# A change to a kernel

A Trainium2 kernel in raw Bass. Each change is traced through the code before it is run; then its result is given, and at the end why.

## The inputs

From the reference program:

~~~python
kernel_name = 'mk_flamingo_gated_d4_seqx_r8_492d82'
~~~

The reference program's inputs, by name, type and shape:

~~~text
x: float32 [4, 512, 128]
ctx_1024: float32 [4, 77, 128]
mask_BxS2_bk0: bool [4, 77]
mask_BxS2_ff1: float32 [4, 77]
mask_Bx1xSxS2_ik1: int32 [4, 1, 512, 77]
g_xattn: float32 [4]
g_ffn: float32 [4]
L0_xattn_ln_x_g: float32 [128]
L0_xattn_ln_x_b: float32 [128]
L0_xattn_ln_l_g: float32 [128]
L0_xattn_ln_l_b: float32 [128]
L0_xattn_q_gamma: float32 [64]
L0_xattn_k_gamma: float32 [64]
L0_xattn_W_q: float32 [128, 128]
L0_xattn_W_kv: float32 [128, 256]
L0_xattn_W_out: float32 [128, 128]
L0_xattn_b_out: float32 [128]
L0_ffn_Wg: float32 [128, 8]
L0_ffn_bg: float32 [8]
L0_ffn_W0: float32 [8, 128, 512]
L0_ffn_b0: float32 [8, 512]
L0_ffn_W1: float32 [8, 128, 512]
L0_ffn_b1: float32 [8, 512]
L0_ffn_W2: float32 [8, 512, 128]
L0_ffn_b2: float32 [8, 128]
L1_xattn_Wq: float32 [128, 128]
L1_xattn_bq: float32 [128]
L1_xattn_Wk: float32 [128, 128]
L1_xattn_bk: float32 [128]
L1_xattn_Wv: float32 [128, 128]
L1_xattn_bv: float32 [128]
L1_xattn_Wo: float32 [128, 128]
L1_xattn_bo: float32 [128]
L1_ffn_router_w: float32 [128, 8]
L1_ffn_router_b: float32 [8]
L1_ffn_w1: float32 [8, 128, 512]
L1_ffn_b1: float32 [8, 512]
L1_ffn_w2: float32 [8, 512, 128]
L1_ffn_b2: float32 [8, 128]
L2_xattn_Wq: float32 [128, 128]
L2_xattn_bq: float32 [128]
L2_xattn_Wk: float32 [128, 128]
L2_xattn_bk: float32 [128]
L2_xattn_Wv: float32 [128, 128]
L2_xattn_bv: float32 [128]
L2_xattn_Wp: float32 [128, 128]
L2_xattn_bp: float32 [128]
L2_ffn_W_fc: float32 [512, 128]
L2_ffn_ln_w: float32 [512]
L2_ffn_ln_b: float32 [512]
L2_ffn_W_proj: float32 [128, 512]
L3_xattn_Wq: float32 [128, 128]
L3_xattn_bq: float32 [128]
L3_xattn_Wk: float32 [128, 128]
L3_xattn_bk: float32 [128]
L3_xattn_Wv: float32 [128, 128]
L3_xattn_bv: float32 [128]
L3_xattn_Wo: float32 [128, 128]
L3_xattn_bo: float32 [128]
L3_ffn_w_gate: float32 [352, 128]
L3_ffn_w_up: float32 [352, 128]
L3_ffn_w_down: float32 [128, 352]
~~~

## The kernel

This version passes the check below. Parts that the changes do not touch are left out, as marked.

~~~python
from contextlib import ExitStack
import numpy as np
import concourse.bass as bass
from concourse import mybir
F32 = mybir.dt.float32
U32 = mybir.dt.uint32
I32 = mybir.dt.int32
U8 = mybir.dt.uint8
BF16 = mybir.dt.bfloat16
ALU = mybir.AluOpType
ACT = mybir.ActivationFunctionType
AX = mybir.AxisListType
B, S, D = 4, 512, 128
CTX = 77
P = 128
TB = S // P
NT = B * TB
T = B * S
H0, DH0 = 2, 64
H, DH = 16, 8
# ... lines 21 to 25 left out
ROWS = H * CTX
RC = -(-ROWS // P)
HALF = H // 2
# ... lines 29 to 59 left out
def flamingo_kernel(nc, x_in, ctx_in, mask0_in, mask3_in, cols_in, rows_in, mats_in, hmask_in, vmask_in, wr_in,
                    e0_w0_in, e0_w1_in, e0_w2_in, e0_b0_in, e0_b1_in, e0_b2_in, e1_w1_in, e1_w2_in, e1_b2_in,
                    ids_in, fc_in, proj_in, gu_in, down_in, xs_rows, ys_rows, xn_rows, y_rows, out):
    with ExitStack() as ctx:
        def sb(name, shape, dt=F32):
# ... lines 65 to 67 left out
        ps = ctx.enter_context(nc.psum_tensor("ps", [P, 8, 512], F32))
# ... lines 69 to 99 left out
        bias1_f = bias1[:, :, :, :].rearrange("p b j k -> p b (j k)")
        cap3 = sb("cap3", [P, NT, CTX])
        resc = sb("resc", [P, 5, D])
        tg = sb("tg", [P, 8])
        tgs = sb("tgs", [P, 1])
# ... lines 105 to 140 left out
        before = sb("before", [P, TB + 1, E])
# ... lines 142 to 168 left out
        sc_sb = wb[:, 0:6, :].rearrange("p a b -> p (a b)")[:, 0:2 * ROWS].rearrange("p (t r) -> p t r", t=2)
        rT = wc[:, 0:5, :, :].rearrange("p a b c -> p (a b c)").rearrange("p (t c q) -> p t c q", t=2, c=RC)
        qT = sb("qT", [P, S])
        mx = sb("mx", [P, 2, H])
        rden = sb("rden", [P, H])
        osb = sb("osb", [P, TB, D])
        oT = sb("oT", [P, S])
# ... lines 176 to 194 left out
        def mat(name):
            return mats[:, MAT[name], :]
        ident = mat("ident")
        def bank(k, n=512, p=P):
            return ps[0:p, k, 0:n]
# ... lines 200 to 206 left out
        xn_ready, xT_ready, xnT_ready = sem("xn_ready"), sem("xT_ready"), sem("xnT_ready")
# ... lines 208 to 211 left out
        a0 = {n: sem("a0_" + n) for n in ["qkv", "qkvc", "ss", "rs", "qkn", "qkT", "qkTc", "s", "mx", "p", "pT",
# ... lines 213 to 219 left out
        att = [None] + [{n: sem(f"att{l}_" + n) for n in ["q", "qc", "s", "sb", "mx", "sub", "t", "p", "pv", "on",
# ... lines 221 to 229 left out
        def wait(eng, s, value):
            if isinstance(value, int) and value <= 0:
                return
            eng.wait_ge(s, value)
# ... lines 234 to 271 left out
        def after(s, b, last):
            return (s, b + 1) if not last else (s + 1, 0)
# ... lines 274 to 321 left out
        def _(pool):
            steps = Steps(pool, pool_step)
            def power(n, ready, done, count, at=0):
                wait(pool, ready, count)
                pool.tensor_tensor(rstd[:, at:at + n], ve[:, at:at + n], mhalf[:, at:at + n], ALU.pow)\
                    .then_inc(done, 1)
            def build_kbd(l, b):
                pool.tensor_tensor(kbd_h[:, bass.ds(b * H, H), :],
                                   kT[:, l - 1, b, :].unsqueeze(1).to_broadcast([P, H, CTX]),
                                   hmask[:, :].unsqueeze(2).to_broadcast([P, H, CTX]), ALU.mult)\
# ... lines 332 to 339 left out
            for b in range(B):
                ins = pool.tensor_copy(kbd_h[:, b * H:b * H + H, :],
                                       ctxT[:, b, :].unsqueeze(1).to_broadcast([P, H, CTX]))
# ... lines 343 to 352 left out
            def stage0(b, last):
                ln(*after(0, b, last))
# ... lines 355 to 358 left out
            def plain(s):
                over_batches(pool, steps, lambda b, last: ln(*after(s, b, last)))
            def attention(s, l):
                a = att[l]
                def shift(b, i):
                    if l == 2:
                        return
                    for hf in range(2):
                        pool.wait_ge(a["mx"], b * 2 * TB + (2 * i + hf + 1))
                        v = sc_sb[:, i % 2, hf * HALF * CTX:(hf + 1) * HALF * CTX].rearrange("p (h k) -> p h k", h=HALF)
                        m = mx[:, i % 2, hf * HALF:(hf + 1) * HALF]
# ... lines 370 to 387 stand in the diff
                else:
                    over_batches(pool, steps, body)
            pool.wait_ge(x1["zero"], 48)
            ln(1, 1)
            for b in range(B):
                if b + 2 < B:
                    ln(1, b + 2)
                pool.wait_ge(x0["at"], b + 1)
                for i in range(TB * b, TB * b + TB):
                    for k in range(TOP):
                        at = bass.IndirectOffsetOnAxis(ap=xs_at[:, i, k:k + 1], axis=0)
# ... lines 399 to 401 left out
            for j in range(NS):
                if j >= RING:
                    pool.wait_ge(x0["tx"], j - RING + 1)
                at = bass.IndirectOffsetOnAxis(ap=tile_at[:, j:j + 1], axis=0)
# ... lines 406 to 408 left out
            def back(b):
                wait(pool, x0["back"], b * (TB * TOP * 16))
                for i in range(b * TB, b * TB + TB):
                    for k in range(TOP):
                        at = bass.IndirectOffsetOnAxis(ap=ys_at[:, i, k:k + 1], axis=0)
                        pool.indirect_dma_start(y_back[:, i, k, :], None, ys_rows[:, :], at)\
                            .then_inc(x0["back"], 16)
            back(0)
# ... lines 417 to 421 left out
            def fetch(e):
                pool.wait_ge(x1["ix"], e + 1)
                wait(pool, x1["T"], e - 1)
                for j in range(SLOT_TILES):
                    at = bass.IndirectOffsetOnAxis(ap=slot_row[:, e, j:j + 1], axis=0)
# ... lines 427 to 430 left out
            for e in range(E):
# ... lines 432 to 434 left out
                wait(pool, x1["added"], e * SLOT_TILES * 16)
                for j in range(SLOT_TILES):
                    at = bass.IndirectOffsetOnAxis(ap=slot_row[:, e, j:j + 1], axis=0)
# ... lines 438 to 443 left out
            def stage5(b, last):
                hidden(b, 1)
                ln(*after(5, b, last))
# ... lines 447 to 456 left out
        def _(pe):
            def transpose_xn(s, b):
                pe.wait_ge(xn_ready, b + (s * B + 1))
                k = b + s * B
                if not (isinstance(k, int) and k == 0):
                    pe.wait_ge(xnT_ready, k)
                for i in range(TB):
                    src = xn0[:, bass.ds(b * TB + i, 1), :].rearrange("p a d -> p (a d)") if s == 1 else xn[:, i, :]
                    ins = pe.transpose(ps[:, 7, i * P:(i + 1) * P], src, ident)
                ins.then_inc(xT_ready, 1)
# ... lines 467 to 494 left out
            for b in range(B):
# ... lines 496 to 500 left out
                for c in range(RC):
                    h0 = FIRST_HEAD[c]
                    ins = pe.matmul(ps[:, 2 * b + c // 7, c % 7 * 72:c % 7 * 72 + 72],
                                    kbd[:, b * ROWS + c * P:b * ROWS + (c + 1) * P],
                                    mats[:, MAT["wv1"]:MAT["wv3"] + 1:4, h0 * DH:(h0 + WIN) * DH],
# ... lines 506 to 508 left out
            for b in range(B):
                ins = pe.transpose(ps[:, 0, b * CTX:(b + 1) * CTX], qkn[0:CTX, b, 0, :], ident[0:CTX, 0:CTX])
# ... lines 511 to 514 left out
            def att0(b, last):
                a = a0
                pe.wait_ge(a["qkn"], b + 1)
                for t in range(2):
                    for i in range(TB):
                        ins = pe.transpose(ps[:, 4 + t, i * P:(i + 1) * P], qkn[:, i, t, :], ident)
                    ins.then_inc(a["qkT"], 1)
                pe.wait_ge(a["qkTc"], b * 2 + 2)
                def scores(u):
                    i, h = u // 2, u % 2
                    if u >= 2:
                        pe.wait_ge(a["p"], b * 8 + (u - 1))
                    q = qT0[:, i * P:(i + 1) * P]
                    pe.matmul(ps[:, 2 * h, 512 - CTX:512], q,
                              kc0[:, h, bass.ds(b, 1), :].rearrange("p a k -> p (a k)"), start=True, stop=True)
                    pe.matmul(ps[:, 2 * h + 1, :], q, kT0[:, h, :], start=True, stop=True)\
                        .then_inc(a["s"], 1)
                def turn(u):
                    h = u % 2
                    pe.wait_ge(a["p"], b * 8 + (u + 1))
                    if u >= 1:
                        pe.wait_ge(a["pTv"], b * 8 + u)
                        pe.wait_ge(a["pTa"], b * 8 + u)
                    for c in range(TB):
                        pe.transpose(ps[:, 4, c * P:(c + 1) * P], p0[:, h, CTX + c * P:CTX + (c + 1) * P], ident)
                    pe.transpose(ps[0:CTX, 5, 0:P], p0[:, h, 0:CTX], ident).then_inc(a["pT"], 1)
                def values(u):
                    i, h = u // 2, u % 2
                    pe.wait_ge(a["pTv"], b * 8 + (u + 1))
                    pe.wait_ge(a["pTa"], b * 8 + (u + 1))
                    o = ps[:, 6, i * P + h * DH0:i * P + (h + 1) * DH0]
                    for c in range(TB):
                        pe.matmul(o, pT0[:, h, c, :],
                                  v0[:, bass.ds(b * TB + c, 1), h * DH0:(h + 1) * DH0].rearrange("p a d -> p (a d)"),
                                  start=(c == 0), stop=False)
                    pe.matmul(o, pT0[0:CTX, h, TB, :],
                              vc0[:, bass.ds(b, 1), h * DH0:(h + 1) * DH0].rearrange("p a d -> p (a d)"),
                              start=False, stop=True).then_inc(a["pv"], 1)
                scores(0)
                scores(1)
                for u in range(8):
                    turn(u)
                    if u + 2 < 8:
                        scores(u + 2)
                    if u == 3:
                        transpose_xn(*after(0, b, last))
                    if u >= 4 and not last:
                        if u == 4:
                            pe.wait_ge(xnT_ready, b + 2)
                        else:
# ... lines 565 to 580 stand in the diff
            pe.wait_ge(pre_act, 6)
            transpose_xn(0, 0)
            pe.wait_ge(xnT_ready, 1)
            for i in range(TB):
                qkv0(0, i, i)
            over(att0)
            def logits(m, b):
                for i in range(TB):
                    ins = pe.matmul(ps[:, 6, i * E:(i + 1) * E], xnT[:, i * P:(i + 1) * P], wr[:, m * E:(m + 1) * E],
                                    start=True, stop=True)
                ins.then_inc(router["logits"], 1)
            def route0(b, last):
                pe.wait_ge(xnT_ready, b + (B + 1))
# ... lines 594 to 597 left out
                pe.matmul(ps[:, 5, 0:TB * E], mat("lower"), gts[:, 0:TB * E], start=True, stop=False)
                pe.matmul(ps[:, 5, 0:TB * E], mat("ones"), before[:, 0:TB, :].rearrange("p i e -> p (i e)"),
# ... lines 600 to 604 left out
            pe.matmul(ps[:, 5, 0:E], mat("ones"), before[:, TB, :], start=True, stop=True).then_inc(x0["cnt"], 1)
            def turn_x(base, k):
                pe.wait_ge(x0_got[k % RING], base * (16 // RING) + (k // RING + 1) * 16)
                pe.transpose(ps[:, 5, 0:P], xt[:, k % RING, :], ident).then_inc(x0["tx"], 1)
            def up0(base, k):
                e = pe.value_load(tile_e[0:1, bass.ds(base + k, 1)], min_val=0, max_val=E - 1)
                pe.wait_ge(x0["txc"], base + (k + 1))
                pe.matmul(bank(k % 2), xtT[:, k % 2, :], wa[:, bass.ds(e, 1), :].rearrange("p a n -> p (a n)"),
                          start=True, stop=True)
                pe.matmul(bank(2 + k % 2), xtT[:, k % 2, :], wb[:, bass.ds(e, 1), :].rearrange("p a n -> p (a n)"),
                          start=True, stop=True).then_inc(x0["h"], 1)
            def turn_h(base, k):
                pe.wait_ge(x0["hm"], base + (k + 1))
                wait(pe, x0["htc"], base + k)
                for c in range(HC):
                    ins = pe.transpose(ps[:, 4, c * P:(c + 1) * P], hg[:, k % 2, c * P:(c + 1) * P], ident)
                ins.then_inc(x0["ht"], 1)
            def down0(base, k, more=None, last=False):
                e = pe.value_load(tile_e[0:1, bass.ds(base + k, 1)], min_val=0, max_val=E - 1)
                if last:
                    pe.wait_ge(x0["htc"], base + (k + 1))
                wait(pe, x0["ye"], base + (k - 1))
                if more is not None:
                    more(6 + k % 2)
                for c in range(HC):
                    ins = pe.matmul(ps[:, 6 + k % 2, 0:P], hmT[k % 2][:, c * P:(c + 1) * P],
                                    wc[:, bass.ds(e, 1), c, :].rearrange("p a d -> p (a d)"), start=(c == 0),
                                    stop=(c == HC - 1))
                ins.then_inc(x0["y"], 1)
            def magnitudes(k):
                pe.wait_ge(lw_dve, 1)
                pe.matmul(ps[:, k, P:P + 2], mat("ones"), small[:, 0, 0:2], start=True, stop=True)
            def ln_row(k):
                pe.wait_ge(lw_dve, 2)
                for c in range(HC):
                    pe.matmul(ps[:, k, 2 * P:3 * P], osb[:, c, :], projq[:, c, :], start=(c == 0), stop=(c == HC - 1))
# ... lines 641 to 662 left out
            for t in range(2):
                for c in range(3):
                    ins = pe.transpose(ps[:, 5 + t, c * P:(c + 1) * P],
                                       raw[:, 2 * HID + (3 * t + c) * D:2 * HID + (3 * t + c + 1) * D], ident)
            for c, (o, n) in enumerate(C3):
                ins = pe.transpose(ps[0:n, 4, c * P:(c + 1) * P], raw_down[:, o:o + n], ident)
# ... lines 669 to 671 left out
            def attention(s, l):
                a = att[l]
                def queries(b):
                    pe.wait_ge(xnT_ready, b + (s * B + 1))
                    pe.matmul(bank(7), mat(f"wq{l}"), xnT[:, :], start=True, stop=True).then_inc(a["q"], 1)
                def scores(b, i):
                    if i == 0:
                        pe.wait_ge(a["qc"], b + 1)
                        pe.wait_ge(kbd_ready, b + ((l - 1) * B + 1))
                    for hf in range(2):
                        u = 2 * i + hf
                        wait(pe, a["sb"], b * 8 + (u - 1))
                        for j in range(2):
                            ins = pe.matmul(ps[:, 2 * hf + j, 0:4 * CTX], qT[:, i * P:(i + 1) * P],
                                            kbd_h[:, bass.ds(b * H + (HALF * hf + 4 * j), 4), :]
                                            .rearrange("p h k -> p (h k)"), start=True, stop=True)
                        ins.then_inc(a["s"], 1)
                def turn(b, i):
# ... lines 690 to 699 stand in the diff
                                               sc_sb[:, i % 2, c * P:c * P + r], ident)
# ... lines 701 to 708 stand in the diff
                                        vaug_w[0:r, l - 1, bass.ds(b, 1), c * VW:(c + 1) * VW]
                                        .rearrange("p a w -> p (a w)"),
# ... lines 711 to 732 stand in the diff
                pe.wait_ge(xnT_ready, b + (3 * B + 1))
                logits(1, b)
                if not last:
                    transpose_xn(3, b + 1)
                pe.wait_ge(router["shifted"], b + (B + 1))
            over(route1)
            with pe.Fori(0, BITS // 2) as k:
                pe.wait_ge(tk_cnt, k + 1)
                pe.matmul(ps[:, 0, 0:3 * E], mat("ones"), small[:, 2, 0:3 * E], start=True, stop=True)\
                    .then_inc(tk_tot, 1)
            pe.wait_ge(tk_cnt, BITS // 2 + 1)
            pe.matmul(ps[:, 0, 0:E], mat("ones"), small[:, 2, 0:E], start=True, stop=True).then_inc(tk_tot, 1)
            def ranks(k, chosen):
                pe.matmul(ps[:, k, 0:NT * E], mat("lower"), chosen(0, NT * E), start=True, stop=False,
                          skip_group_check=True)
                for t in range(1, NT):
                    ins = pe.matmul(ps[:, k, t * E:NT * E], mat("ones"), chosen(0, (NT - t) * E), start=False,
# ... lines 750 to 761 left out
            def up1(e):
                pe.wait_ge(x1["Tc"], e + 1)
                wait(pe, x1["hr"], e - 1)
# ... lines 765 to 768 left out
            def down1(e):
                pe.wait_ge(x1["hr"], e + 1)
                wait(pe, x1["ys"], e - 1)
                for j in range(SLOT_TILES):
                    o = ps[:, 4 + e % 2, j * D:(j + 1) * D]
                    pe.matmul(o, mat("ones")[0:1, :], b2_row[:, e * D:(e + 1) * D], start=True, stop=False)
# ... lines 775 to 783 left out
            for e in range(E):
                pe.wait_ge(x1_got[e % 2], (e // 2 + 1) * SLOT_TILES * 16)
                wait(pe, x1["Tc"], e)
                for j in range(SLOT_TILES):
                    ins = pe.transpose(ps[:, 7, j * P:(j + 1) * P], xg[:, e * SLOT_TILES + j, :], ident)
# ... lines 789 to 798 left out
            def up2(b, i):
                if i == 0:
                    pe.wait_ge(xnT_ready, b + (5 * B + 1))
                wait(pe, f2["g"], b * TB + (i - 1))
# ... lines 803 to 828 left out
            def up3(b, i):
                if i == 0:
                    pe.wait_ge(xnT_ready, b + (7 * B + 1))
                wait(pe, f3["u"], b * TB + (i - 1))
# ... lines 833 to 859 left out
        def _(act):
# ... lines 861 to 868 left out
            def copy_xT(s, b):
                act.wait_ge(xT_ready, b + (s * B + 1))
                if s == 0:
                    act.activation(xnT[:, :], bank(7), ACT.Identity, bias=col("lnl_b"), scale=col("lnl_g"))\
                        .then_inc(xnT_ready, 1)
                else:
                    act.activation(xnT[:, :], bank(7), ACT.Copy).then_inc(xnT_ready, 1)
            def over(main):
                over_batches(act, None, main)
            act.wait_ge(ld_small, 8 * 16)
            act.activation(tg[:, :], row("g"), ACT.Tanh).then_inc(pre_act, 1)
            act.wait_ge(pre_pe, 1)
            act.activation(ctxT[:, :, :].rearrange("p b k -> p (b k)"), bank(1, B * CTX), ACT.Copy)\
                .then_inc(pre_act, 1)
            act.wait_ge(pre_pe, 3)
            act.activation(xnT[:, 0:B * CTX], bank(0, B * CTX), ACT.Identity, bias=col("lnx_b"), scale=col("lnx_g"))\
                .then_inc(pre_act, 1)
            act.wait_ge(pre_pe, 4)
            for l in (1, 2, 3):
                ins = act.activation(kT[:, l - 1, :, :].rearrange("p b k -> p (b k)"), bank(2 + l, B * CTX),
# ... lines 889 to 891 left out
            for b in range(B):
                v = ps[0:CTX, 6 + b // 2, b % 2 * 2 * D:(b % 2 + 1) * 2 * D]
                act.activation(qk[0:CTX, b, 0, :], v[:, 0:D], ACT.Copy)
                ins = act.activation(vc0[:, b, :], v[:, D:2 * D], ACT.Copy)
# ... lines 896 to 898 left out
            for h in range(H0):
                ins = act.activation(kc0[:, h, :, :].rearrange("p b k -> p (b k)"), bank(0, B * CTX), ACT.Copy,
                                     scale=kgam[:, 1 + h:2 + h])
            ins.then_inc(pre_act, 1)
            def copy_qkv(b, i, k):
                act.wait_ge(a0["qkv"], b * TB + (i + 1))
                act.activation(qk[:, i, :, :].rearrange("p a d -> p (a d)"), ps[:, k, 0:2 * D], ACT.Copy)
                act.activation(v0[:, bass.ds(b * TB + i, 1), :].rearrange("p a d -> p (a d)"), ps[:, k, 2 * D:3 * D],
                               ACT.Copy).then_inc(a0["qkvc"], 1)
            def att0(b, last):
                a = a0
                act.wait_ge(a["qkT"], b * 2 + 1)
                act.activation(qT0[:, :], bank(4), ACT.Copy).then_inc(a["qkTc"], 1)
                act.wait_ge(a["qkT"], b * 2 + 2)
                for h in range(H0):
                    ins = act.activation(kT0[:, h, :], bank(5), ACT.Copy, scale=kgam[:, 1 + h:2 + h])
                ins.then_inc(a["qkTc"], 1)
                def copy_ctx(u):
                    act.wait_ge(a["pT"], b * 8 + (u + 1))
                    if u >= 2:
                        act.wait_ge(a["pv"], b * 8 + (u - 1))
                    act.activation(pT0[0:CTX, u % 2, TB, :], ps[0:CTX, 5, 0:P], ACT.Copy).then_inc(a["pTa"], 1)
                for u in range(8):
                    act.wait_ge(a["mx"], b * 8 + (u + 1))
                    if u >= 2:
                        act.wait_ge(a["pT"], b * 8 + (u - 1))
                    s2 = ps[:, 2 * (u % 2):2 * (u % 2) + 2, :].rearrange("p a n -> p (a n)")[:, 512 - CTX:1024]
                    act.activation(p0[:, u % 2, :], s2, ACT.Exp, bias=nmax0[:, u:u + 1],
                                   accum_out=sum0[:, u:u + 1]).then_inc(a["p"], 1)
                    if u >= 1:
                        copy_ctx(u - 1)
                    if u == 4:
                        copy_xT(*after(0, b, last))
                    if u >= 5 and not last:
                        copy_qkv(b + 1, u - 5, 7)
# ... lines 934 to 943 stand in the diff
            over(att0)
            def route0(b, last):
                if not last:
                    copy_xT(1, b + 1)
                act.wait_ge(router["shifted"], b + 1)
                act.activation(small[:, 4, 0:TB], small[:, 3, 0:TB], ACT.Exp).then_inc(router["exp"], 1)
            over(route0)
            def copy_x(base, k):
                act.wait_ge(x0["tx"], base + (k + 1))
                act.activation(xtT[:, k % 2, :], ps[:, 5, 0:P], ACT.Copy).then_inc(x0["txc"], 1)
            def tile(base, k):
# ... lines 955 to 957 left out
                act.activation(hmT[k % 2][:, :], bank(4), ACT.Copy).then_inc(x0["htc"], 1)
# ... lines 959 to 964 left out
            for t in range(2):
                act.activation(guT[:, t, :], ps[:, 5 + t, 0:I3], ACT.Copy)
            for c, (o, n) in enumerate(C3):
                ins = act.activation(downT[0:n, c, :], ps[0:n, 4, c * P:(c + 1) * P], ACT.Copy)
            ins.then_inc(lw_act, 1)
            copy_xT(2, 0)
            def attention(s, l):
                a = att[l]
                scale = DH ** -0.5 if l == 3 else 1.0
                def queries(b):
# ... lines 975 to 982 stand in the diff
                        if g < 2:
                            ins = act.activation(rT[:, i % 2, 4 * g:4 * g + 4, :].rearrange("p c q -> p (c q)"),
                                                 bank(4 + n % 2), ACT.Exp, scale=scale)
                        else:
                            for c in (8, 9):
                                r = CHUNK_ROWS[c]
                                ins = act.activation(rT[0:r, i % 2, c, :], ps[0:r, 4 + n % 2, (c - 8) * P:(c - 7) * P],
# ... lines 990 to 1004 stand in the diff
                if not last:
                    copy_xT(3, b + 1)
                act.wait_ge(router["shifted"], b + (B + 1))
                act.activation(small[:, 4, 0:TB * E], small[:, 3, 0:TB * E], ACT.Exp).then_inc(router["exp"], 1)
            over(route1)
            for e in range(E):
                act.wait_ge(x1["T"], e + 1)
                wait(act, x1["h"], e - 1)
                act.activation(xgT[:, e % 2, :], bank(7, CAP), ACT.Copy).then_inc(x1["Tc"], 1)
                act.wait_ge(x1["h"], e + 1)
                wait(act, x1["y"], e - 1)
# ... lines 1016 to 1022 left out
            def gelu(b, i):
                act.wait_ge(f2["h"], b * TB + (i + 1))
                wait(act, f2["T"], b * TB + (i - 1))
                act.activation(gact[:, i % 2, :], bank(i % 2), ACT.Gelu).then_inc(f2["g"], 1)
            def ffn2(b, last):
                for i in range(TB):
# ... lines 1029 to 1031 left out
                    act.activation(hg[:, i % 2, :], bank(2 + i % 2), ACT.Copy).then_inc(f2["Tc"], 1)
                    if i + 2 < TB:
                        gelu(b, i + 2)
                    elif not last:
                        gelu(b + 1, i + 2 - TB)
                    if i == 1:
                        copy_xT(*after(5, b, last))
# ... lines 1039 to 1042 left out
            def tanh(b, i):
                act.wait_ge(f3["h"], b * TB + (i + 1))
                wait(act, f3["u"], b * TB + (i - 1))
                act.activation(th[:, i % 2, :], ps[:, 2 * (i % 2), 0:I3], ACT.Tanh, scale=0.5).then_inc(f3["t"], 1)
            def ffn3(b, last):
                for i in range(TB):
# ... lines 1049 to 1051 left out
                    act.activation(gact[:, i % 2, 0:2 * P], ps[:, 4 + i % 2, 0:2 * P], ACT.Copy)
                    n = C3[2][1]
                    act.activation(gact[0:n, i % 2, 2 * P:3 * P], ps[0:n, 4 + i % 2, 2 * P:3 * P], ACT.Copy)\
# ... lines 1055 to 1057 left out
                    elif not last:
# ... lines 1059 to 1065 left out
        def _(dve):
            steps = Steps(dve, dve_step)
            V = dve
            def stats(src, n_tiles, p=P, at=0):
                for i in range(n_tiles):
                    ins = V.bn_stats(st[0:p, i, :], src(i))
# ... lines 1072 to 1096 left out
            def ln_b(s, b):
                k = b + s * B
                V.wait_ge(ln_rstd, k + 1)
                wait(V, xT_ready, k)
                if s == 3:
                    wait(V, x1["rows"], b * 16)
                for i in range(TB):
                    dst = xn0[:, bass.ds(b * TB + i, 1), :].rearrange("p a d -> p (a d)") if s == 1 else xn[:, i, :]
# ... lines 1105 to 1122 left out
            def residual(b, y, gate, l):
                steps(V.scalar_tensor_tensor(out=xb(b), in0=y.rearrange("p (i d) -> p i d", i=TB), scalar=gate,
                                             in1=xb(b), op0=ALU.mult, op1=ALU.add))
                if l is not None:
                    steps(V.tensor_tensor(xb(b), xb(b), resc[:, l:l + 1, :].to_broadcast([P, TB, D]), ALU.add))
# ... lines 1128 to 1182 left out
            for b in range(B):
                V.wait_ge(pre_pe, 6 + b)
                for l in (1, 2, 3):
                    for c0, c1 in ((0, 7), (7, RC)):
                        n = c1 - c0
                        src = ps[:, 2 * b + c0 // 7, 0:n * 72].rearrange("p (c l w) -> p c l w", c=n, l=3)[:, :, l - 1, :]
# ... lines 1189 to 1206 left out
            def att0(b, last):
                a = a0
                def copy_p(u):
                    V.wait_ge(a["pT"], b * 8 + (u + 1))
                    if u >= 2:
                        V.wait_ge(a["pv"], b * 8 + (u - 1))
                    V.tensor_copy(pT0[:, u % 2, 0:TB, :].rearrange("p c q -> p (c q)"), bank(4)).then_inc(a["pTv"], 1)
                for u in range(8):
# ... lines 1215 to 1219 left out
                    V.tensor_reduce(nmax0[:, u:u + 1], s2, AX.X, ALU.max, negate=True).then_inc(a["mx"], 1)
# ... lines 1221 to 1231 left out
                V.wait_ge(a["pv"], b * 8 + 8)
                steps(V.reciprocal(rsum0[:, :], sum0[:, :]))
                V.tensor_tensor(osb[:, :, :].rearrange("p i (h d) -> p (i h) d", h=H0),
                                bank(6).rearrange("p (n d) -> p n d", d=DH0),
                                rsum0[:, :].unsqueeze(2).to_broadcast([P, TB * H0, DH0]), ALU.mult).then_inc(a["on"], 1)
# ... lines 1237 to 1255 left out
            def route0(b):
# ... lines 1257 to 1281 left out
                V.sem_inc(x0["sel"], 1)
# ... lines 1283 to 1302 left out
                V.sem_inc(x0["at"], 1)
# ... lines 1304 to 1308 left out
            V.sem_inc(x0["sel"], 1)
# ... lines 1310 to 1344 left out
            V.sem_inc(x0["meta"], 1)
# ... lines 1346 to 1357 left out
            def evacuate(base, k, e, more=None):
                V.wait_ge(x0["y"], base + (k + 1))
                wait(V, x0_yst[k % 2], base * 8 + k // 2 * 16)
                if more is not None:
                    more(6 + k % 2)
                V.tensor_tensor(yt[:, k % 2, :], ps[:, 6 + k % 2, 0:P],
                                b2r[:, bass.ds(e, 1), :].rearrange("p a d -> p (a d)"), ALU.add)\
                    .then_inc(x0["ye"], 1)
            w_raw = raw[:, 0:2 * HID].rearrange("p (t n) -> p t n", t=2)
            def late_magnitudes(k):
                steps(V.tensor_scalar(small[:, 1, 0:2], ps[:, k, P:P + 2], 1.0 / (D * HID), 1e-6, ALU.mult, ALU.add))
                steps(V.reciprocal(small[:, 2, 0:2], small[:, 1, 0:2]))
            def late_row(k):
                steps(V.tensor_scalar(resc[:, 4, :], ps[:, k, 2 * P:3 * P], tg[:, 6:7], None, ALU.mult))
            def late_weights(j):
                if j == 12:
                    V.wait_ge(ld_late, 64)
                    V.tensor_reduce(small[:, 0, 0:2], w_raw, AX.X, ALU.add, apply_absolute_value=True)\
                        .then_inc(lw_dve, 1)
                if j in (24, 25):
                    t = j - 24
                    dst = fcq[:, :] if t == 0 else projq[:, :, :].rearrange("p c d -> p (c d)")
                    V.tensor_scalar(dst, w_raw[:, t, :], small[:, 2, t:t + 1], 0.5, ALU.mult, ALU.is_gt)
                    steps(V.tensor_scalar(w_raw[:, t, :], w_raw[:, t, :], small[:, 2, t:t + 1], -0.5, ALU.mult,
                                          ALU.is_lt))
                    steps(V.tensor_tensor(dst, dst, w_raw[:, t, :], ALU.subtract))
                if j == 25:
                    for c in range(HC):
                        V.tensor_scalar(projw[:, c, :], projq[:, c, :], col("ln_w", c), None, ALU.mult)
                        ins = V.tensor_scalar(osb[:, c, :], mat("ones"), col("ln_b", c), None, ALU.mult)
# ... lines 1388 to 1395 left out
                if j == 37:
                    V.sem_inc(lw_dve, 1)
            def tile0(base, k):
# ... lines 1399 to 1405 left out
                V.tensor_tensor(gact[:, k % 2, :], bank(2 + k % 2), b1r[:, bass.ds(e, 1), :]
                                .rearrange("p a n -> p (a n)"), ALU.add).then_inc(x0["ub"], 1)
                steps(V.tensor_tensor(hg[:, k % 2, :], bank(k % 2), b0r[:, bass.ds(e, 1), :]
# ... lines 1409 to 1418 left out
            def add_back(b):
                V.wait_ge(x0["back"], b * (TB * TOP * 16) + TB * TOP * 16)
                y = y_back[:, bass.ds(b * TB, TB), :, :]
                for k in range(TOP):
                    ins = V.tensor_tensor(y[:, :, k, :], y[:, :, k, :], pick_w[:, bass.ds(b * TB, TB), k:k + 1]
                                          .to_broadcast([P, TB, D]), ALU.mult)
                steps(ins)
                steps(V.tensor_tensor(y[:, :, 0, :], y[:, :, 0, :], y[:, :, 1, :], ALU.add))
                steps(V.scalar_tensor_tensor(out=xb(b), in0=y[:, :, 0, :], scalar=tg[:, 4:5], in1=xb(b),
                                             op0=ALU.mult, op1=ALU.add))
            add_back(0)
            ln_a(2, 0)
# ... lines 1431 to 1498 stand in the diff
                if not last:
                    ln_a(3, b + 1)
                lg = logits(1, b)
                steps(V.tensor_reduce(small[:, 2, 0:TB], lg, AX.X, ALU.max))
                V.tensor_tensor(small[:, 3, 0:TB * E].rearrange("p (i e) -> p i e", e=E), lg,
                                small[:, 2, 0:TB].unsqueeze(2).to_broadcast([P, TB, E]), ALU.subtract)\
                    .then_inc(router["shifted"], 1)
                if not last:
                    ln_b(3, b + 1)
                V.wait_ge(router["exp"], b + (B + 1))
                ex = small[:, 4, 0:TB * E].rearrange("p (i e) -> p i e", e=E)
                steps(V.tensor_reduce(small[:, 5, 0:TB], ex, AX.X, ALU.add))
                steps(V.reciprocal(small[:, 6, 0:TB], small[:, 5, 0:TB]))
                steps(V.tensor_tensor(sc1[:, bass.ds(b * TB, TB), :], ex,
                                      small[:, 6, 0:TB].unsqueeze(2).to_broadcast([P, TB, E]), ALU.mult))
# ... lines 1514 to 1521 left out
            with V.Fori(0, BITS // 2) as k:
                steps.restart()
                steps(V.tensor_tensor(tries, best.to_broadcast([P, 3, E]), bits, ALU.bitwise_or))
                for n in range(3):
                    ins = V.tensor_tensor(reach[:, n, :, :], sc_e,
                                          tries[:, n, :].bitcast(F32).unsqueeze(2).to_broadcast([P, E, NT]),
                                          ALU.is_ge)
                steps(ins)
                V.tensor_reduce(small[:, 2, 0:3 * E].rearrange("p (k e) -> p k e", e=E), reach, AX.X, ALU.add)\
# ... lines 1531 to 1533 left out
                steps(V.tensor_scalar(enough, bank(0, 3 * E).rearrange("p (k e) -> p k e", e=E), float(CAP), None,
# ... lines 1535 to 1540 left out
            cut = best[:, 0, :].bitcast(F32).unsqueeze(1).to_broadcast([P, NT, E])
            V.tensor_tensor(above, sc1[:, :, :], cut, ALU.is_gt)
            steps(V.tensor_tensor(equal, sc1[:, :, :], cut, ALU.is_equal))
            V.tensor_reduce(small[:, 2, 0:E], gts[:, :].rearrange("p (t e) -> p e t", e=E), AX.X, ALU.add)\
                .then_inc(tk_cnt, 1)
            V.tensor_copy(iota_s[:, :], rows[:, ROW["slots"][0]:ROW["slots"][0] + CAP])
            V.tensor_copy(known[:, :, :, 0:2], ids[:, :, :].unsqueeze(2).to_broadcast([P, NT, E, 2]))
            steps(V.tensor_copy(known[:, :, :, 2], sc1[:, :, :]))
            steps(V.tensor_tensor(slot[:, :, :], sc1[:, :, :], known[:, :, :, 2], ALU.subtract))
            steps(V.tensor_copy(known[:, :, :, 3], slot[:, :, :]))
            steps(V.tensor_tensor(known[:, :, :, 4], slot[:, :, :], known[:, :, :, 3], ALU.subtract))
            V.wait_ge(tk_tot, BITS // 2 + 1)
            steps(V.tensor_scalar(small[:, 3, 0:E], bank(0, E), -1.0, float(CAP), ALU.mult, ALU.add))
            V.wait_ge(tk_rank, 1)
            chosen = wsel[:, :, :]
            steps(V.tensor_tensor(chosen, bank(1, NT * E).rearrange("p (t e) -> p t e", e=E),
                                  small[:, 3, 0:E].unsqueeze(1).to_broadcast([P, NT, E]), ALU.is_lt))
# ... lines 1558 to 1562 left out
            steps(V.tensor_tensor(slot[:, :, :], slot[:, :, :], bank(2, NT * E).rearrange("p (t e) -> p t e", e=E),
                                  ALU.add))
            def onehots(e):
                wait(V, x1["iv"], e - 1)
# ... lines 1567 to 1578 left out
            for e in range(E):
# ... lines 1580 to 1587 left out
                V.sem_inc(x1["ix"], 1)
# ... lines 1589 to 1627 left out
            def ffn3(b, last):
# ... lines 1629 to 1646 left out
                V.sem_inc(out_ready, 1)
            over(ffn3)
def constants():
    ident = np.eye(P, dtype=np.float32)
# ... lines 1651 to 1658 left out
def lay_out(a):
    ident, ones, lower, hmask, vmask = constants()
# ... lines 1661 to 1717 left out
~~~

## The check

Each version is built for the chip and then run in the instruction-level simulator with its race detector on. The run must end, and the outputs must be finite and agree with the reference within bounds. A version can fail by a data race, a semaphore race, a deadlock, NaN or inf, wrong values, a read of memory that it has not written, or a refusal by the build. The simulator fills memory that was never written with NaN and refuses most reads of bytes that still belong to an earlier tile. The race detector takes semaphore waits and drains, with what follows from them, as order. Queue order serves between TensorE's matmuls and transposes, except in the row-tile case below; on another engine it does not order a compute instruction's write after an earlier compute instruction's read, whatever the distance. It also counts as data races, when nothing orders them, two engines on one PSUM bank and 32-partition quadrant, reads included; two matmuls from different row tiles of one tiling mode into one bank and quadrant; and two Pool instructions in which different Q7 cores both read or both write the same 16 partitions, the cores being counted from each operand's start partition. A wait on an engine's compute instruction covers its earlier compute instructions. Most reads of SBUF or PSUM bytes last written under another tensor's name are refused, padding included.

## Change 1, to the kernel above

~~~diff
--- before.py
+++ after.py
@@ -370,18 +370,23 @@
                         pool.tensor_tensor(v, v, m.unsqueeze(2).to_broadcast([P, HALF, CTX]), ALU.subtract)\
                             .then_inc(a["sub"], 1)
                 def body(b, last):
-                    if s == 2 and not last:
-                        back(b + 1)
-                    shift(b, 1)
                     ln(*after(s, b, last))
-                    shift(b, 2)
                     shift(b, 3)
+                    if s == 2 and b + 2 < B:
+                        back(b + 2)
                     if not last:
                         shift(b + 1, 0)
                     if l < 3:
                         pool.wait_ge(a["s"], b * 2 * TB + 2 * TB)
                         build_kbd(l + 1, b)
+                    if not last:
+                        shift(b + 1, 1)
+                        shift(b + 1, 2)
                 shift(0, 0)
+                if s == 2:
+                    back(1)
+                shift(0, 1)
+                shift(0, 2)
                 if s == 2:
                     for b in range(B):
                         body(b, b == B - 1)
@@ -565,16 +570,17 @@
                             pe.wait_ge(a["qkvc"], b * TB + (TB + u - 4))
                         qkv0(b + 1, u - 4, 7)
                     values(u)
-                project(b, a, 0)
-            def project(b, a, l):
-                n_on = 1 if l == 0 else TB
+                turn_o(b, a, 4, 1)
+                project(b, a, 0, 5)
+            def turn_o(b, a, k, n_on):
                 pe.wait_ge(a["on"], b * n_on + n_on)
                 for i in range(TB):
-                    ins = pe.transpose(ps[:, 4, i * P:(i + 1) * P], osb[:, i, :], ident)
+                    ins = pe.transpose(ps[:, k, i * P:(i + 1) * P], osb[:, i, :], ident)
                 ins.then_inc(a["oT"], 1)
+            def project(b, a, l, k):
                 pe.wait_ge(a["oTc"], b + 1)
                 for i in range(TB):
-                    ins = pe.matmul(ps[:, 5, i * P:(i + 1) * P], oT[:, i * P:(i + 1) * P], mat(f"wo{l}"),
+                    ins = pe.matmul(ps[:, k, i * P:(i + 1) * P], oT[:, i * P:(i + 1) * P], mat(f"wo{l}"),
                                     start=True, stop=True)
                 ins.then_inc(a["y"], 1)
             pe.wait_ge(pre_dve, 8)
@@ -690,10 +696,7 @@
                     pe.wait_ge(a["sub"], b * 8 + (2 * i + 2))
                     for g in range(3):
                         n = 3 * i + g
-                        if n >= 2:
-                            pe.wait_ge(a["p"], b * 12 + (n - 1))
-                        if n == 1:
-                            pe.wait_ge(a["x"], b + 1)
+                        wait(pe, a["p"], b * 12 + (n - 1))
                         for c in range(4 * g, min(4 * g + 4, RC)):
                             r = CHUNK_ROWS[c]
                             ins = pe.transpose(ps[0:r, 4 + n % 2, (c % 4) * P:(c % 4 + 1) * P],
@@ -701,8 +704,7 @@
                         ins.then_inc(a["t"], 1)
                 def values(b, i):
                     pe.wait_ge(a["p"], b * 12 + (3 * i + 3))
-                    if i >= 1:
-                        pe.wait_ge(a["on"], b * TB + i)
+                    wait(pe, a["on"], b * TB + i)
                     for c in range(RC):
                         r, h0 = CHUNK_ROWS[c], FIRST_HEAD[c]
                         ins = pe.matmul(ps[:, 6, h0 * (DH + 1):(h0 + WIN) * (DH + 1)], rT[0:r, i % 2, c, :],
@@ -711,22 +713,36 @@
                                         start=(c == 0), stop=(c == RC - 1), skip_group_check=True)
                     ins.then_inc(a["pv"], 1)
                 def main(b, last):
-                    for i in range(TB):
-                        if i + 1 < TB:
-                            scores(b, i + 1)
-                        elif not last:
-                            scores(b + 1, 0)
-                        turn(b, i)
-                        if i >= 1:
-                            values(b, i - 1)
-                        if i == 1:
-                            transpose_xn(*after(s, b, last))
-                        if i == 2 and not last:
-                            queries(b + 1)
-                    values(b, TB - 1)
-                    project(b, a, l)
+                    values(b, 0)
+                    scores(b, 3)
+                    turn(b, 2)
+                    pe.wait_ge(a["x"], b + 1)
+                    transpose_xn(*after(s, b, last))
+                    values(b, 1)
+                    if not last:
+                        queries(b + 1)
+                    turn(b, 3)
+                    if not last:
+                        scores(b + 1, 0)
+                    values(b, 2)
+                    if not last:
+                        scores(b + 1, 1)
+                        turn(b + 1, 0)
+                    values(b, 3)
+                    if not last:
+                        scores(b + 1, 2)
+                    else:
+                        pe.wait_ge(xnT_ready, s * B + (B + 1))
+                    turn_o(b, a, 7, TB)
+                    if not last:
+                        turn(b + 1, 1)
+                    project(b, a, l, 7)
                 queries(0)
                 scores(0, 0)
+                scores(0, 1)
+                turn(0, 0)
+                scores(0, 2)
+                turn(0, 1)
                 over(main)
             attention(2, 1)
             def route1(b, last):
@@ -934,10 +950,10 @@
                 copy_ctx(7)
                 if not last:
                     copy_qkv(b + 1, TB - 1, 7)
-                copy_oT(b, a)
-            def copy_oT(b, a):
+                copy_oT(b, a, 4)
+            def copy_oT(b, a, k):
                 act.wait_ge(a["oT"], b + 1)
-                act.activation(oT[:, :], bank(4), ACT.Copy).then_inc(a["oTc"], 1)
+                act.activation(oT[:, :], bank(k), ACT.Copy).then_inc(a["oTc"], 1)
             copy_xT(0, 0)
             for i in range(TB):
                 copy_qkv(0, i, i)
@@ -975,8 +991,7 @@
                     act.wait_ge(a["q"], b + 1)
                     act.activation(qT[:, :], bank(7), ACT.Identity, bias=col(f"bq{l}")).then_inc(a["qc"], 1)
                 def exps(b, i):
-                    if i >= 2:
-                        act.wait_ge(a["pv"], b * TB + (i - 1))
+                    wait(act, a["pv"], b * TB + (i - 1))
                     for g in range(3):
                         n = 3 * i + g
                         act.wait_ge(a["t"], b * 12 + (n + 1))
@@ -990,15 +1005,19 @@
                                                      ACT.Exp, scale=scale)
                         ins.then_inc(a["p"], 1)
                 def main(b, last):
-                    exps(b, 0)
-                    exps(b, 1)
+                    exps(b, 2)
                     copy_xT(*after(s, b, last))
-                    exps(b, 2)
                     if not last:
                         queries(b + 1)
                     exps(b, 3)
-                    copy_oT(b, a)
+                    if not last:
+                        exps(b + 1, 0)
+                    copy_oT(b, a, 7)
+                    if not last:
+                        exps(b + 1, 1)
                 queries(0)
+                exps(0, 0)
+                exps(0, 1)
                 over(main)
             attention(2, 1)
             def route1(b, last):
@@ -1431,68 +1450,67 @@
             ln_b(2, 0)
             def attention(s, l):
                 a = att[l]
+                def shift(b, i):
+                    for hf in range(2):
+                        u = 2 * i + hf
+                        V.wait_ge(a["s"], b * 8 + (u + 1))
+                        wait(V, a["t"], b * 12 + (3 * i - 3))
+                        src = ps[:, 2 * hf:2 * hf + 2, 0:4 * CTX]
+                        dst = sc_sb[:, i % 2, hf * HALF * CTX:(hf + 1) * HALF * CTX]
+                        m = mx[:, i % 2, hf * HALF:(hf + 1) * HALF]
+                        if l == 2:
+                            steps(V.tensor_reduce(m, src.rearrange("p j (h k) -> p j h k", h=4), AX.X, ALU.max))
+                            V.tensor_tensor(dst.rearrange("p (j h k) -> p j h k", j=2, h=4),
+                                            src.rearrange("p j (h k) -> p j h k", h=4),
+                                            m.rearrange("p (j h) -> p j h", j=2).unsqueeze(3)
+                                            .to_broadcast([P, 2, 4, CTX]), ALU.subtract).then_inc(a["sub"], 1)
+                            V.wait_ge(a["sub"], b * 8 + (u + 1))
+                            V.sem_inc(a["sb"], 1)
+                            continue
+                        if l == 1:
+                            ins = V.scalar_tensor_tensor(
+                                out=dst.rearrange("p (j n) -> p j n", j=2), in0=src, scalar=DH ** -0.5,
+                                in1=bias1_f[:, bass.ds(b, 1), :].to_broadcast([P, 2, 4 * CTX]),
+                                op0=ALU.mult, op1=ALU.add)
+                        else:
+                            ins = V.tensor_tensor(
+                                dst.rearrange("p (h k) -> p h k", h=HALF).rearrange("p (j h) k -> p j h k", j=2),
+                                src.rearrange("p j (h k) -> p j h k", h=4),
+                                cap3[:, bass.ds(b * TB + i, 1), :].unsqueeze(1).to_broadcast([P, 2, 4, CTX]),
+                                ALU.min)
+                        ins.then_inc(a["sb"], 1)
+                        V.wait_ge(a["sb"], b * 8 + (u + 1))
+                        V.tensor_reduce(m, dst.rearrange("p (h k) -> p h k", h=HALF), AX.X, ALU.max)\
+                            .then_inc(a["mx"], 1)
+                def norm(b, i):
+                    V.wait_ge(a["pv"], b * TB + (i + 1))
+                    o = ps[:, 6, 0:H * (DH + 1)].rearrange("p (h w) -> p h w", h=H)
+                    steps(V.reciprocal(rden[:, :], o[:, :, DH]))
+                    V.tensor_tensor(osb[:, i, :].rearrange("p (h d) -> p h d", h=H), o[:, :, 0:DH],
+                                    rden[:, :].unsqueeze(2).to_broadcast([P, H, DH]), ALU.mult)\
+                        .then_inc(a["on"], 1)
                 def main(b, last):
-                    def shift(b, i):
-                        for hf in range(2):
-                            u = 2 * i + hf
-                            V.wait_ge(a["s"], b * 8 + (u + 1))
-                            if i != 1:
-                                wait(V, a["t"], b * 12 + (3 * i - 3))
-                            src = ps[:, 2 * hf:2 * hf + 2, 0:4 * CTX]
-                            dst = sc_sb[:, i % 2, hf * HALF * CTX:(hf + 1) * HALF * CTX]
-                            m = mx[:, i % 2, hf * HALF:(hf + 1) * HALF]
-                            if l == 2:
-                                steps(V.tensor_reduce(m, src.rearrange("p j (h k) -> p j h k", h=4), AX.X, ALU.max))
-                                V.tensor_tensor(dst.rearrange("p (j h k) -> p j h k", j=2, h=4),
-                                                src.rearrange("p j (h k) -> p j h k", h=4),
-                                                m.rearrange("p (j h) -> p j h", j=2).unsqueeze(3)
-                                                .to_broadcast([P, 2, 4, CTX]), ALU.subtract).then_inc(a["sub"], 1)
-                                V.wait_ge(a["sub"], b * 8 + (u + 1))
-                                V.sem_inc(a["sb"], 1)
-                                continue
-                            if l == 1:
-                                ins = V.scalar_tensor_tensor(
-                                    out=dst.rearrange("p (j n) -> p j n", j=2), in0=src, scalar=DH ** -0.5,
-                                    in1=bias1_f[:, bass.ds(b, 1), :].to_broadcast([P, 2, 4 * CTX]),
-                                    op0=ALU.mult, op1=ALU.add)
-                            else:
-                                ins = V.tensor_tensor(
-                                    dst.rearrange("p (h k) -> p h k", h=HALF).rearrange("p (j h) k -> p j h k", j=2),
-                                    src.rearrange("p j (h k) -> p j h k", h=4),
-                                    cap3[:, bass.ds(b * TB + i, 1), :].unsqueeze(1).to_broadcast([P, 2, 4, CTX]),
-                                    ALU.min)
-                            ins.then_inc(a["sb"], 1)
-                            V.wait_ge(a["sb"], b * 8 + (u + 1))
-                            V.tensor_reduce(m, dst.rearrange("p (h k) -> p h k", h=HALF), AX.X, ALU.max)\
-                                .then_inc(a["mx"], 1)
-                    def norm(i):
-                        V.wait_ge(a["pv"], b * TB + (i + 1))
-                        o = ps[:, 6, 0:H * (DH + 1)].rearrange("p (h w) -> p h w", h=H)
-                        steps(V.reciprocal(rden[:, :], o[:, :, DH]))
-                        V.tensor_tensor(osb[:, i, :].rearrange("p (h d) -> p h d", h=H), o[:, :, 0:DH],
-                                        rden[:, :].unsqueeze(2).to_broadcast([P, H, DH]), ALU.mult)\
-                            .then_inc(a["on"], 1)
-                    if last is None:
-                        shift(b, 0)
-                        return
-                    shift(b, 1)
                     if s == 2 and not last:
                         add_back(b + 1)
                     ln_a(*after(s, b, last))
-                    shift(b, 2)
+                    norm(b, 0)
                     ln_b(*after(s, b, last))
-                    norm(0)
                     shift(b, 3)
-                    norm(1)
+                    norm(b, 1)
                     if not last:
                         shift(b + 1, 0)
-                    norm(2)
-                    norm(3)
+                    norm(b, 2)
+                    if not last:
+                        shift(b + 1, 1)
+                    norm(b, 3)
+                    if not last:
+                        shift(b + 1, 2)
                     V.wait_ge(a["y"], b + 1)
-                    residual(b, bank(5), tgs[:, 0:1] if l == 2 else tg[:, l:l + 1], l)
+                    residual(b, bank(7), tgs[:, 0:1] if l == 2 else tg[:, l:l + 1], l)
                     V.sem_inc(a["x"], 1)
                 V.sem_inc(a["x"], 1)
-                main(0, None)
+                for i in range(3):
+                    shift(0, i)
                 over(main)
             attention(2, 1)
             def route1(b, last):
~~~

### Trace

1. Hunks in diff order.
   - Pool: `body` starts with `ln`. `shift(0,1)` and `shift(0,2)` move to the prologue, behind `shift(0,0)`. Inside a body, `shift(b+1,1)` and `shift(b+1,2)` follow `build_kbd`. `back(1)` is in the prologue and `back(b+2)` in the body (`x0["back"]`, `y_back`).
   - PE: `project` splits into `turn_o(b,a,k,n_on)` and `project(b,a,l,k)`. att0 keeps banks 4 and 5; attention uses bank 7 for both.
   - PE `turn`: the `x` wait at n=1 goes, and the `p` wait becomes general. `values` always waits on `on`.
   - PE `main` is reordered across batches; `x` is now awaited before `transpose_xn`.
   - ACT: `copy_oT` takes a bank. `exps` waits on `pv` generally, and its order shifts.
   - DVE: `shift` and `norm` are hoisted, the `t` wait covers i=1, three shifts form a prologue, and the residual reads bank 7.

2. Pool `back`. `back(1)` waits for N = TB\*TOP\*16, so `back(0)` has landed. Body 0 issues `back(2)` behind a wait for 2N, and body 1 issues `back(3)` behind 3N. b=2 and b=3 issue nothing. `add_back(b+1)` waits for (b+2)N. Can `back(b+2)` increments satisfy it early? No: `wait(pool, x0["back"], b * (TB * TOP * 16))` lets them issue only once that count is full. This fits the Trainium skill's DMA page, where only the full count means landed data. Batches use different `y_back` columns; its allocation is among the left-out lines.

3. Scores buffer `sc_sb[i%2]`. `shift(b,i)` on DVE waits for t ≥ 12b+3i-3, the end of `turn` two tiles earlier. For (0,2) that is 3, `turn(0,0)`. For (1,0) it is 9, `turn(0,2)`. For (1,1) it is 12, `turn(0,3)`. (0,0) and (0,1) give -3 and 0, which the integer test skips, as nothing of this stage precedes them. `mx[i%2]` is freed by the same wait, since `turn` waits for `sub` and Pool has read `mx` by then. At l=2 DVE reads `mx` itself and then waits on `a["sub"]`.

4. Banks 0 to 3. `scores` waits sb ≥ 8b+u-1. For (1,0), u=0: 7, meaning unit 6 of batch 0, the previous user of banks 0 and 1, has been read. For (0,2), u=4: 3, unit 2 read.

5. Banks 4 and 5. Does losing the `x` wait at n=1 uncover a reader of bank 5? The old reader was the residual, which now reads bank 7. `turn` waits p ≥ 12b+n-1: n=0 of b=1 gives 11, so exponent group 10, the previous user of bank 4, is finished. n=1 gives 12, group 11 on bank 5. At stage entry, `turn(0,0)` waits for `sub` 2, which follows DVE's `shift(0,0)` and so every earlier DVE read of bank 5. ACT's earlier reads lie behind `qc`.

6. Bank 7, the riskiest place, run for b=0. `transpose_xn` waits x ≥ 1 (the opening `sem_inc`). `queries(1)` waits for `xnT_ready`, so ACT has read the transpose. `turn_o(0,a,7,TB)` overwrites the query product: `scores(1,0)` earlier on PE has waited `qc` ≥ 2, so ACT has read it. `project` overwrites the same bank after `pe.wait_ge(a["oTc"], b + 1)`. DVE reads it after `y`. The next `transpose_xn` waits x ≥ 2, posted after the residual's `steps`. ACT's next bank-7 read needs that transpose, so ACT and DVE never read bank 7 together.

7. Bank 7 on the last batch. There is no `queries`, but `pe.wait_ge(xnT_ready, s * B + (B + 1))` equals the count posted by `copy_xT(s+1,0)`. After the stage, route1's next bank-7 write is `transpose_xn(3,1)`, which waits for `xn_ready` from `ln_b(3,1)`, queued on DVE after `residual` has been awaited through `steps`. The first ffn2 and ffn3 lines using other banks are left out; the printed transposes follow the same `xn_ready` path.

8. Bank 6 and `rden`. `values(b,i)` waits on ≥ 4b+i, so norm of the previous tile has read. (1,0): 4, `norm(0,3)`. Could `reciprocal` overwrite `rden` while an earlier multiply reads it? Each `norm` waits for `pv`, whose `values` waited for the preceding `on`, which includes that multiply. The former gap at i=0 is closed by the unconditional wait.

9. SBUF reuse. `rT[i%2]`: `exps(b,i)` waits pv ≥ 4b+i-1; (1,0) gives 3 and (1,1) gives 4, both `values` two tiles back. `qT`: `queries(1)` on PE comes after `scores(0,3)`, the last reader. `osb`: `norm(1,0)` comes after `y` of batch 0, hence after `turn_o(0)`. `oT`: `turn_o(1)` follows `project(0)` on PE. `kbd_h`: `build_kbd(l+1,b)` waits s ≥ 8b+8, after `scores(b,3)`.

10. LayerNorm buffers. `ln_a` of the next batch follows the prologue shifts, or a residual, whose waits cover earlier DVE reads. `ln_b` waits xT_ready ≥ k before overwriting `xn`. On the last batch `ln_a(s+1,0)` reads batch 0, whose residual is long complete. The `gps` partner `ln` sits first in Pool's body, matching DVE.

11. Deadlock, prologue. PE: `scores(0,1)` needs sb 1, 2 from `shift(0,0)`. `turn(0,0)` needs Pool's `shift(0,0)`. `scores(0,2)` needs sb 3, 4 from `shift(0,1)`, which has no `t` wait. `turn(0,1)` needs p 2 to 4; ACT's `exps(0,0)` and the first group of `exps(0,1)` supply them. DVE `shift(0,2)` needs t 3, already posted. It closes.

12. Deadlock, middle. `values(0,0)` feeds `norm(0,0)`, then `ln_b`, then `transpose_xn`. `turn(0,2)` precedes `transpose_xn` and needs only Pool's `shift(0,2)`. ACT runs `exps(0,2)`, `copy_xT`, `queries(1)`, `exps(0,3)` in the order PE supplies them. `turn(0,3)` needs Pool's `shift(0,3)`, fed by DVE after `ln_b`. DVE `shift(1,0)` needs s from `scores(1,0)` and t 9. `norm(0,2)` needs `values(0,2)`, placed just after `scores(1,0)`. `turn(1,0)` needs `shift(1,0)` and p up to 13 at n=14; at n=14 that is `exps(1,0)` group 0, and ACT reaches it before `copy_oT`. `scores(1,2)` needs `shift(1,1)`, ahead of `norm(0,3)` on DVE. `turn_o` needs `norm(0,3)`. `turn(1,1)` at n=5 needs p 16, supplied by `exps(1,1)` after `copy_oT`, whose `oT` is already posted. Then `project` releases DVE, whose `shift(1,2)` needed only t 15 and s. No cycle remains.

13. The `b+1` arguments work on expressions already used for `scores(b+1,0)` and `shift(b+1,0)`. No new operand changes engine or memory class. att0 passes banks 4 and 5 with n_on 1, as before.

14. No fault is found. The riskiest new access is the residual's read of bank 7 against the next transpose; `pe.wait_ge(a["x"], b + 1)` closes it. Remaining doubt lies in left-out bank uses of ffn2 and ffn3 and in the aliasing of `y_back`. The forecast is a pass.

Verdict before the run: it passes the check (chance of passing: 85 in 100).

### Result

The version passed the check.

## Why change 1 passed

A near version deadlocked:

~~~text
DeadlockException: Deadlock detected!
simulate(): machine quiescent with 22 timeline(s) still parked — deadlock:
  core 0 I-155: parked on SemWait { wait: SyncWait { sync_type: semaphore, id: 118, ant_name: Some("xn_ready"), wait_mode: sem_ge_imm, wait_value: Some(13), wait_reg: None }, receive_overhead_ns: 0 }
  core 0 I-3742: parked on SemWait { wait: SyncWait { sync_type: semaphore, id: 180, ant_name: Some("att1_p"), wait_mode: sem_ge_reg, wait_value: None, wait_reg: Some("PE_tmp_3739") }, receive_overhead_ns: 29 }
[cut]
~~~

From that version to this one:

~~~diff
--- before.py
+++ after.py
@@ -1006,6 +1006,6 @@
                         ins.then_inc(a["p"], 1)
                 def main(b, last):
+                    exps(b, 2)
                     copy_xT(*after(s, b, last))
-                    exps(b, 2)
                     if not last:
                         queries(b + 1)
~~~

The tightest place is the order of ACT against PE in attention `main`. PE now runs `turn(b, 2)` before `transpose_xn(*after(s, b, last))`. Its groups have n = 6, 7, 8, and `wait(pe, a["p"], b * 12 + (n - 1))` asks for 12b+5, 12b+6 and 12b+7. The exponents of tiles 0 and 1 post only 12b+6; count 12b+7 comes from the first group of `exps(b, 2)`. ACT therefore has to issue `exps(b, 2)` before `copy_xT`, which waits for the `xT_ready` of that transpose, behind the turn on PE. This version does so. `exps(b, 2)` itself needs only pv ≥ 4b+1, from `values(b, 0)` earlier on PE, and the `t` counts of the turn.

The near version differs only in placing `copy_xT` first. ACT then waits for PE's transpose while PE waits for ACT's seventh exponent group. The message shows PE's side of this: `I-3742`, whose wait value is in the register `PE_tmp_3739`, is parked on `att1_p`; no line for ACT is printed. Its wait value is not printed; 7, in batch 0, is likely. The other printed line, the first of the two, `xn_ready` ≥ 13, belongs to stage 3 batch 0 and is likely a later waiter, since PE is already parked. The rule comes from the code: in-order issue plus the two waits.

On a chip. No chip run of this version is shown, and a pass in the simulator leaves that open.

The trace in hindsight. The forecast was right. Step 12 decided it and states the right ACT order, but gives the wrong reason. "needs only Pool's `shift(0,2)`" is false: `turn(0,2)` also needs p up to 7, the first group of `exps(0,2)`, so the one dependency that makes the order matter was missed. Its "at n=14" is also false: in `turn(1,0)` the code's n is 2 and the wait is 12+1 = 13.

Step 8's "former gap at i=0" is false: before the change `values(b+1,0)` followed `project(b)`, which awaited on ≥ 4b+4. Step 14 names the bank 7 read as riskiest; the near run points to the exponent order. Step 10's `gps` is not a printed name. The doubts about `y_back` and the left-out ffn2 and ffn3 lines are settled for the simulator only.

To carry over. When a software-pipelining change moves a block ahead of a handoff on one engine, compute the largest semaphore count that block awaits and check that the partner engine posts it before its own wait on that handoff.
